# Slot order of the grouped-convolution phase changed from group-major to half-major, with the matching waits for window reload, weight load, projection and output reuse

A Trainium2 kernel in raw Bass, reviewed for correctness before it was run.

## The reference

~~~python
import numpy as np
import jax
import jax.numpy as jnp
def _softmax(x, axis=-1):
    return jax.nn.softmax(x, axis=axis)
def _gelu(x):
    return jax.nn.gelu(x, approximate=True)
def _silu(x):
    return jax.nn.silu(x)
def _sigmoid(x):
    return jax.nn.sigmoid(x)
def _layernorm(x, axis=-1, eps=1e-05):
    m = jnp.mean(x, axis=axis, keepdims=True)
    v = jnp.var(x, axis=axis, keepdims=True)
    return (x - m) / jnp.sqrt(v + eps)
def _scatter_add(tgt, idx, src, axis=0):
    return tgt.at[idx].add(src)
def _segment_sum(src, seg, n):
    return jax.ops.segment_sum(src, seg, n)
kernel_name = 'mk_conv_seq_d2_conv_nchw1024_r2_0e93b4'
def setup_inputs(seed: int=0):
    np.random.seed(seed)
    _w = jnp.asarray
    def _rec_inputs():
        import jax
        import jax.numpy as jnp
        _gk = jax.random.key(seed)
        x = -0.0003929 + 0.9999 * jax.random.normal(jax.random.fold_in(_gk, 1), (16, 512, 32, 32), jnp.float32)
        return x
    x = _rec_inputs()
    def _L0_conv_setup():
        import jax, jax.numpy as jnp
        import numpy as np
        NUM_MODELS = 32
        IN_CHANNELS = 16
        HIDDEN = 64
        B, H, W = (16, 32, 32)
        def _perceive(x):
            b, mc, h, w = x.shape
            padded = jnp.pad(x, ((0, 0), (0, 0), (1, 1), (1, 1)))
            shifts = [x]
            for r in (-1, 0, 1):
                for c in (-1, 0, 1):
                    if r == 0 and c == 0:
                        continue
                    shifts.append(padded[:, :, r + 1:r + 1 + h, c + 1:c + 1 + w])
            return jnp.concatenate(shifts, axis=1)
        key = jax.random.key(seed)
        k1, k2, k3, k4, k5 = jax.random.split(key, 5)
        M, C, Hd = (NUM_MODELS, IN_CHANNELS, HIDDEN)
        x = jax.random.normal(k1, (B, M * C, H, W), dtype=jnp.float32)
        w1 = jax.random.normal(k2, (M, Hd, 9 * C), dtype=jnp.float32) * 0.05
        b1 = jax.random.normal(k3, (M * Hd,), dtype=jnp.float32) * 0.05
        w2 = jax.random.normal(k4, (M, C, Hd), dtype=jnp.float32) * 0.05
        b2 = jax.random.normal(k5, (M * C,), dtype=jnp.float32) * 0.05
        return {'x': x, 'w1': w1, 'b1': b1, 'w2': w2, 'b2': b2}
    _L0_conv_all = _L0_conv_setup()
    _L0_conv_in = {k: v for k, v in _L0_conv_all.items() if k in ('w1', 'b1', 'w2', 'b2')}
    del _L0_conv_all
    def _L1_conv_setup():
        import jax, jax.numpy as jnp
        import numpy as np
        C = 512
        CI = 128
        BN_EPS = 1e-05
        key = jax.random.key(seed)
        ks = jax.random.split(key, 12)
        B, H, W = (16, 32, 32)
        xavier = lambda k, o, i: jax.random.uniform(k, (o, i), jnp.float32, -np.sqrt(6.0 / (o + i)), np.sqrt(6.0 / (o + i)))
        return {'x': jax.random.normal(ks[0], (B, C, H, W), jnp.float32), 'theta_w': xavier(ks[1], CI, C), 'theta_b': jnp.zeros((CI,), jnp.float32), 'phi_w': xavier(ks[2], CI, C), 'phi_b': jnp.zeros((CI,), jnp.float32), 'g_w': xavier(ks[3], CI, C), 'g_b': jnp.zeros((CI,), jnp.float32), 'w_w': xavier(ks[4], C, CI), 'w_b': jnp.zeros((C,), jnp.float32), 'bn_gamma': jax.random.normal(ks[5], (C,), jnp.float32) * 0.1 + 1.0, 'bn_beta': jax.random.normal(ks[6], (C,), jnp.float32) * 0.1, 'bn_mean': jax.random.normal(ks[7], (C,), jnp.float32) * 0.1, 'bn_var': jax.random.uniform(ks[8], (C,), jnp.float32, 0.5, 1.5)}
    _L1_conv_all = _L1_conv_setup()
    _L1_conv_in = {k: v for k, v in _L1_conv_all.items() if k in ('theta_w', 'theta_b', 'phi_w', 'phi_b', 'g_w', 'g_b', 'w_w', 'w_b', 'bn_gamma', 'bn_beta', 'bn_mean', 'bn_var')}
    del _L1_conv_all
    return {'x': x, 'L0_conv_w1': _L0_conv_in['w1'], 'L0_conv_b1': _L0_conv_in['b1'], 'L0_conv_w2': _L0_conv_in['w2'], 'L0_conv_b2': _L0_conv_in['b2'], 'L1_conv_theta_w': _L1_conv_in['theta_w'], 'L1_conv_theta_b': _L1_conv_in['theta_b'], 'L1_conv_phi_w': _L1_conv_in['phi_w'], 'L1_conv_phi_b': _L1_conv_in['phi_b'], 'L1_conv_g_w': _L1_conv_in['g_w'], 'L1_conv_g_b': _L1_conv_in['g_b'], 'L1_conv_w_w': _L1_conv_in['w_w'], 'L1_conv_w_b': _L1_conv_in['w_b'], 'L1_conv_bn_gamma': _L1_conv_in['bn_gamma'], 'L1_conv_bn_beta': _L1_conv_in['bn_beta'], 'L1_conv_bn_mean': _L1_conv_in['bn_mean'], 'L1_conv_bn_var': _L1_conv_in['bn_var']}
def reference(x, L0_conv_w1, L0_conv_b1, L0_conv_w2, L0_conv_b2, L1_conv_theta_w, L1_conv_theta_b, L1_conv_phi_w, L1_conv_phi_b, L1_conv_g_w, L1_conv_g_b, L1_conv_w_w, L1_conv_w_b, L1_conv_bn_gamma, L1_conv_bn_beta, L1_conv_bn_mean, L1_conv_bn_var):
    import jax
    import jax.numpy as jnp
    def _L0_conv_ref(x, w1, b1, w2, b2):
        import jax, jax.numpy as jnp
        import numpy as np
        NUM_MODELS = 32
        IN_CHANNELS = 16
        HIDDEN = 64
        B, H, W = (16, 32, 32)
        def _perceive(x):
            b, mc, h, w = x.shape
            padded = jnp.pad(x, ((0, 0), (0, 0), (1, 1), (1, 1)))
            shifts = [x]
            for r in (-1, 0, 1):
                for c in (-1, 0, 1):
                    if r == 0 and c == 0:
                        continue
                    shifts.append(padded[:, :, r + 1:r + 1 + h, c + 1:c + 1 + w])
            return jnp.concatenate(shifts, axis=1)
        M, C, Hd = (NUM_MODELS, IN_CHANNELS, HIDDEN)
        b, _, h, w = x.shape
        perception = _perceive(x)
        per_g = perception.reshape(b, M, 9 * C, h, w)
        hdn = jnp.einsum('bmchw,mdc->bmdhw', per_g, w1) + b1.reshape(1, M, Hd, 1, 1)
        hdn = jax.nn.relu(hdn)
        dx = jnp.einsum('bmdhw,mcd->bmchw', hdn, w2) + b2.reshape(1, M, C, 1, 1)
        return x + dx.reshape(b, M * C, h, w)
    def _L1_conv_ref(x, theta_w, theta_b, phi_w, phi_b, g_w, g_b, w_w, w_b, bn_gamma, bn_beta, bn_mean, bn_var):
        import jax, jax.numpy as jnp
        import numpy as np
        C = 512
        CI = 128
        BN_EPS = 1e-05
        B, Cc, H, W = x.shape
        N = H * W
        xf = x.reshape(B, Cc, N)
        theta = jnp.einsum('oc,bcn->bno', theta_w, xf) + theta_b
        phi = jnp.einsum('oc,bcn->bon', phi_w, xf) + phi_b[:, None]
        g = jnp.einsum('oc,bcn->bno', g_w, xf) + g_b
        attn = jax.nn.softmax(jnp.einsum('bno,bom->bnm', theta, phi), axis=-1)
        y = jnp.einsum('bnm,bmo->bno', attn, g)
        z = jnp.einsum('co,bno->bcn', w_w, y) + w_b[None, :, None]
        inv = bn_gamma / jnp.sqrt(bn_var + BN_EPS)
        z = (z - bn_mean[None, :, None]) * inv[None, :, None] + bn_beta[None, :, None]
        return z.reshape(B, Cc, H, W) + x
    def _gn(v, G=32, eps=1e-05):
        B_, C_, H_, W_ = v.shape
        g = v.reshape(B_, G, C_ // G, H_, W_)
        m = jnp.mean(g, axis=(2, 3, 4), keepdims=True)
        s = jnp.var(g, axis=(2, 3, 4), keepdims=True)
        return ((g - m) / jnp.sqrt(s + eps)).reshape(v.shape)
    def _ln_c(v, eps=1e-06):
        m = jnp.mean(v, axis=1, keepdims=True)
        s = jnp.var(v, axis=1, keepdims=True)
        return (v - m) / jnp.sqrt(s + eps)
    def _ln_t(v, eps=1e-05):
        m = jnp.mean(v, axis=-1, keepdims=True)
        s = jnp.var(v, axis=-1, keepdims=True)
        return (v - m) / jnp.sqrt(s + eps)
    def _to_tokens(v):
        B_, C_, H_, W_ = v.shape
        return v.reshape(B_, C_, H_ * W_).transpose(0, 2, 1)
    def _from_tokens(t, like):
        B_, C_, H_, W_ = like.shape
        return t.transpose(0, 2, 1).reshape(B_, C_, H_, W_)
    x = _L0_conv_ref(x, L0_conv_w1, L0_conv_b1, L0_conv_w2, L0_conv_b2)
    x = _L1_conv_ref(x, L1_conv_theta_w, L1_conv_theta_b, L1_conv_phi_w, L1_conv_phi_b, L1_conv_g_w, L1_conv_g_b, L1_conv_w_w, L1_conv_w_b, L1_conv_bn_gamma, L1_conv_bn_beta, L1_conv_bn_mean, L1_conv_bn_var)
    return x
_drawn_inputs = setup_inputs
def setup_inputs(seed=0):
    import zlib
    import numpy as np
    out = dict(_drawn_inputs(seed))
    spreads = {'L1_conv_theta_b': (0.0, 0.1),
     'L1_conv_phi_b': (0.0, 0.1),
     'L1_conv_g_b': (0.0, 0.1),
     'L1_conv_w_b': (0.0, 0.1)}
    factors = {}
    for name, (base, spread) in spreads.items():
        noise = np.random.default_rng([zlib.crc32(name.encode()), seed]).standard_normal(out[name].shape)
        drawn = base * np.exp(spread * noise) if base else spread * noise
        out[name] = jnp.asarray(drawn.astype(out[name].dtype))
    for name, factor in factors.items():
        out[name] = (out[name] * factor).astype(out[name].dtype)
    return out
~~~

## The kernel before

This version passed the check below.

~~~python
import concourse.bass as bass
from concourse import mybir
from contextlib import ExitStack
F32 = mybir.dt.float32
F32R = mybir.dt.float32r
ALU = mybir.AluOpType
ACT = mybir.ActivationFunctionType
AX = mybir.AxisListType
P = 128
BATCH, CHANNELS, SIDE = 16, 512, 32
PIXELS = SIDE * SIDE
PITCH = SIDE + 1
PADDED = PITCH * (SIDE + 2) + 2
BLOCKS = CHANNELS // P
HALF = PIXELS // 2
HALF_ROWS = SIDE // 2
HIDDEN, MODEL_CH, WINDOW = 64, 16, 144
MODELS = 32
PAIRS = MODELS // 2
GROUPS = BLOCKS
GROUP_PAIRS = PAIRS // GROUPS
SLOTS = 2 * GROUPS
SHIFTS = [(0, 0)] + [(r, c) for r in (-1, 0, 1) for c in (-1, 0, 1) if (r, c) != (0, 0)]
QBLOCKS = PIXELS // P
QUARTER = 2 * P
QUARTERS = PIXELS // QUARTER
ROWS_HELD = 4
BN_EPS = 1e-5
UNIT = 32
UNITS = CHANNELS // UNIT
PAIR_UNITS = 2 * WINDOW // UNIT
FIRST, SECOND = 0, 1
INSIDE_ONE = UNITS - P // UNIT
def offset(shift):
    dr, dc = SHIFTS[shift]
    return dr * PITCH + dc
def first_unit(p, which):
    return PAIR_UNITS * p + (0 if which == FIRST else 5)
def shared_unit(p):
    return PAIR_UNITS * p + 4
CROSSING = sorted(first_unit(p, which) for p in range(PAIRS) for which in (FIRST, SECOND)
                  if first_unit(p, which) % UNITS > INSIDE_ONE)
WINDOWS = INSIDE_ONE + 1 + len(CROSSING)
def window_of(unit):
    r = unit % UNITS
    return r if r <= INSIDE_ONE else INSIDE_ONE + 1 + CROSSING.index(unit)
def plain_of(unit):
    return unit % UNITS // 4 * 4
def window_dmas(w):
    return 1 if w <= INSIDE_ONE else 2
FIRST_READ = {}
LAST_GROUP = {}
for _g in range(GROUPS):
    for _q in range(GROUP_PAIRS):
        for _which in (FIRST, SECOND):
            _w = window_of(first_unit(GROUP_PAIRS * _g + _q, _which))
            FIRST_READ.setdefault(_w, (_g, "main", _q))
            LAST_GROUP[_w] = _g
    for _q in range(GROUP_PAIRS):
        _w = plain_of(shared_unit(GROUP_PAIRS * _g + _q))
        FIRST_READ.setdefault(_w, (_g, "shared", _q))
        LAST_GROUP[_w] = _g
for _g in range(GROUPS):
    LAST_GROUP[4 * _g] = max(LAST_GROUP[4 * _g], _g)
READ_ORDER = list(FIRST_READ)
def conv_attention(nc, x, w_mains, w_shareds, w2_pairs, proj_t, ww, per_channel, out):
    with ExitStack() as ctx:
        def sb(name, shape, dt=F32):
            return ctx.enter_context(nc.sbuf_tensor(name, shape, dt))
        def sem(name):
            return ctx.enter_context(nc.semaphore(name))
        windows = sb("windows", [P, WINDOWS, PADDED])
        x1 = sb("x1", [P, BLOCKS, PIXELS])
        x1_hi = sb("x1_hi", [P, BLOCKS, PIXELS], F32R)
        x1_lo = sb("x1_lo", [P, BLOCKS, PIXELS], F32R)
        hidden = sb("hidden", [P, GROUP_PAIRS, HALF])
        w_main = sb("w_main", [P, PAIRS, 2, HIDDEN])
        w_shared = sb("w_shared", [P, GROUPS, 2 * HIDDEN])
        w2s = sb("w2s", [P, PAIRS, 2 * MODEL_CH])
        wp_hi = sb("wp_hi", [P, 3, BLOCKS, P], F32R)
        wp_lo = sb("wp_lo", [P, 3, BLOCKS, P], F32R)
        ww_hi = sb("ww_hi", [P, CHANNELS], F32R)
        ww_lo = sb("ww_lo", [P, CHANNELS], F32R)
        arena = sb("arena", [P, 6 * PIXELS], F32R)
        probs = sb("probs", [P, 2, PIXELS])
        y_hi = sb("y_hi", [P, QUARTER], F32R)
        y_lo = sb("y_lo", [P, QUARTER], F32R)
        ident = sb("ident", [P, P])
        columns = sb("columns", [P, per_channel.shape[1]])
        b1s, b2s, pbs = columns[:, 0:16], columns[:, 16:20], columns[:, 20:23]
        bn = columns[:, 23:43].rearrange("p (v k) -> p v k", v=5)
        inv = sb("inv", [P, BLOCKS])
        shift = sb("shift", [P, BLOCKS])
        bn_a = sb("bn_a", [P, BLOCKS])
        bn_b = sb("bn_b", [P, BLOCKS])
        neg_max = sb("neg_max", [P, 2])
        row_sum = sb("row_sum", [P, ROWS_HELD])
        row_inv = sb("row_inv", [P, ROWS_HELD])
        def in_arena(at, blocks, cols):
            return arena[:, at * PIXELS:at * PIXELS + blocks * cols].rearrange("p (b c) -> p b c", b=blocks)
        tp_hi, tp_lo = in_arena(0, 2, PIXELS), in_arena(2, 2, PIXELS)
        g_hi, g_lo = in_arena(4, QBLOCKS, P), in_arena(5, QBLOCKS, P)
        pt_hi, pt_lo = (x1_lo[:, 2 * e:2 * e + 2, :].rearrange("p k n -> p (k n)").rearrange(
            "p (b c) -> p b c", b=QBLOCKS) for e in range(2))
        hidden_halves = hidden[:, :, :].rearrange("p q n -> p (q n)").rearrange("p (s n) -> p s n", s=2)
        softmax_rows = [probs[:, 0, :], probs[:, 1, :], hidden_halves[:, 0, :], hidden_halves[:, 1, :]]
        g_t = hidden_halves[:, 1, :]
        probs_flat = probs[:, :, :].rearrange("p e n -> p (e n)")
        wp_raw = probs_flat[:, 0:3 * BLOCKS * P].rearrange("p (w k o) -> p w k o", w=3, k=BLOCKS)
        ww_raw = probs_flat[:, 3 * BLOCKS * P:4 * BLOCKS * P].rearrange("p (k o) -> p k o", k=BLOCKS)
        ps = ctx.enter_context(nc.psum_tensor("ps", [P, 8, HALF], F32))
        HIDDEN_BANKS, BANK_T, BANK_Y, BANK_DX = 6, 4, 6, 7
        WB, GAMMA, BETA, MEAN, VAR = range(5)
        def hidden_bank(s, q):
            return (GROUP_PAIRS * s + q) % HIDDEN_BANKS
        def y_bank(j):
            return BANK_Y + j % 2
        def z_bank(j, v):
            return y_bank(j + 1 - v)
        score_banks = [ps[:, 0:2, :], ps[:, 2:4, :]]
        def shifted(image, shift_of, half):
            at = (1 + HALF_ROWS * half) * PITCH + 1 + offset(shift_of)
            return image[:, at:at + HALF_ROWS * PITCH].rearrange("p (h w) -> p h w", w=PITCH)[:, :, 0:SIDE]
        columns_loaded = sem("columns_loaded")
        w_main_loaded = [sem(f"w_main_loaded_{g}") for g in range(GROUPS)]
        w_shared_loaded = sem("w_shared_loaded")
        w2_loaded = sem("w2_loaded")
        w_l1_loaded = sem("w_l1_loaded")
        window_loaded = [sem(f"window_loaded_{w}") for w in range(WINDOWS)]
        ident_zero = sem("ident_zero")
        ident_ready = sem("ident_ready")
        wp_rounded = sem("wp_rounded")
        wp_split = sem("wp_split")
        bn_step = sem("bn_step")
        var_ready = sem("var_ready")
        std_ready = sem("std_ready")
        ww_scaled = sem("ww_scaled")
        ww_transposed = sem("ww_transposed")
        ww_rounded = sem("ww_rounded")
        ww_split = sem("ww_split")
        hidden_summed = sem("hidden_summed")
        hidden_ready = sem("hidden_ready")
        dx_summed = sem("dx_summed")
        x1_ready = sem("x1_ready")
        x1_rounded = sem("x1_rounded")
        x1_split = sem("x1_split")
        projected = sem("projected")
        proj_biased = sem("proj_biased")
        tp_split = sem("tp_split")
        scored = sem("scored")
        max_found = sem("max_found")
        exp_done = sem("exp_done")
        inv_done = sem("inv_done")
        normalized = sem("normalized")
        transposed = sem("transposed")
        t_rounded = sem("t_rounded")
        t_split = sem("t_split")
        y_summed = sem("y_summed")
        y_rounded = sem("y_rounded")
        y_split = sem("y_split")
        z_summed = sem("z_summed")
        out_added = sem("out_added")
        stored = [sem("stored_0"), sem("stored_1")]
        TH, PH, G = 0, 1, 2
        PROJECTIONS = [(0, TH, 2), (0, PH, 3), (1, PH, 6), (0, G, 4), (1, G, 5), (1, TH, 6)]
        def proj_step(half, w):
            return [p[:2] for p in PROJECTIONS].index((half, w))
        T_PER = 2 * (QBLOCKS + 1)
        SLOT_PAIRS = SLOTS * GROUP_PAIRS
        block = ctx.enter_context(nc.Block())
        @block.sync
        def _(sp):
            def load_window(n, w):
                if w <= INSIDE_ONE:
                    sp.dma_start(windows[:, w, :], x[n, w * UNIT:w * UNIT + P, :]).then_inc(window_loaded[w], 16)
                    return
                unit = CROSSING[w - INSIDE_ONE - 1]
                s, r = divmod(unit, UNITS)
                rows = (UNITS - r) * UNIT
                sp.dma_start(windows[0:rows, w, :], x[n, r * UNIT:CHANNELS, :]).then_inc(window_loaded[w], 16)
                delta = offset(s + 1) - offset(s)
                a, b = max(0, -delta), min(PADDED, PADDED - delta)
                sp.dma_start(windows[rows:P, w, a:b], x[n, 0:P - rows, a + delta:b + delta]
                             ).then_inc(window_loaded[w], 16)
            def load_freed(n, grp):
                sp.wait_ge(hidden_summed, ((n - 1) * SLOTS + 2 * grp + 2) * GROUP_PAIRS)
                for w in READ_ORDER:
                    if LAST_GROUP[w] == grp:
                        if w == 4 * grp:
                            sp.wait_ge(x1_ready, (n - 1) * SLOTS + 2 * grp + 2)
                        load_window(n, w)
            def store_quarter(n, j):
                sp.wait_ge(out_added, n * 8 + 2 * j + 2)
                sp.dma_start(out[n, :, j * QUARTER:(j + 1) * QUARTER].rearrange("(k p) n -> p k n", p=P),
                             x1[:, :, j * QUARTER:(j + 1) * QUARTER]).then_inc(stored[j // 2], 16)
            def batch(n, has_next, has_second):
                if has_next:
                    load_freed(n + 1, GROUPS - 1)
                for j in range(QUARTERS):
                    store_quarter(n, j)
                if has_second:
                    for grp in range(GROUPS - 1):
                        load_freed(n + 2, grp)
            def load_w_main(grp):
                pairs = slice(GROUP_PAIRS * grp, GROUP_PAIRS * (grp + 1))
                sp.dma_start(w_main[:, pairs, :, :], w_mains[:, pairs]).then_inc(w_main_loaded[grp], 16)
            load_w_main(0)
            for w in READ_ORDER:
                if FIRST_READ[w] == (0, "shared", 0):
                    sp.dma_start(w_shared[:, :, :], w_shareds).then_inc(w_shared_loaded, 16)
                    sp.dma_start(columns[:, :], per_channel).then_inc(columns_loaded, 16)
                if FIRST_READ[w][0] == 0:
                    load_window(0, w)
            sp.dma_start(w2s[:, :, :], w2_pairs).then_inc(w2_loaded, 16)
            for grp in range(1, GROUPS):
                load_w_main(grp)
                for w in READ_ORDER:
                    if FIRST_READ[w][0] == grp:
                        load_window(0, w)
            for w in range(3):
                sp.dma_start(wp_raw[:, w, :, :], proj_t[w].rearrange("(k p) o -> p k o", p=P)).then_inc(w_l1_loaded, 16)
            sp.dma_start(ww_raw, ww.rearrange("(k p) o -> p k o", p=P)).then_inc(w_l1_loaded, 16)
            for grp in range(GROUPS - 1):
                load_freed(1, grp)
            with sp.Fori(0, BATCH - 2) as n:
                batch(n, True, True)
            batch(BATCH - 2, True, False)
            batch(BATCH - 1, False, False)
            for s in stored:
                sp.wait_ge(s, 16 * 2 * BATCH)
        W_L1_DMAS = 4
        @block.tensor
        def _(pe):
            mm = nc.tensor.matmul
            def await_window(n, w, grp, kind, q):
                if FIRST_READ[w] == (grp, kind, q):
                    pe.wait_ge(window_loaded[w], (n + 1) * window_dmas(w) * 16)
            def await_bank(n, s, q):
                i = GROUP_PAIRS * s + q
                if i >= HIDDEN_BANKS:
                    pe.wait_ge(hidden_ready, n * SLOT_PAIRS + i - HIDDEN_BANKS + 1)
                elif not (isinstance(n, int) and n == 0):
                    if s == 0:
                        pe.wait_ge(exp_done, (n - 1) * QBLOCKS + QBLOCKS - 1 + q // 2)
                    elif q == 0:
                        pe.wait_ge(t_split, n * T_PER)
            def hidden_main(n, s, q):
                grp, half = divmod(s, 2)
                p = GROUP_PAIRS * grp + q
                await_bank(n, s, q)
                for which in (FIRST, SECOND):
                    unit = first_unit(p, which)
                    w = window_of(unit)
                    if half == 0:
                        await_window(n, w, grp, "main", q)
                    rows = slice(HIDDEN * which, HIDDEN * (which + 1))
                    mm(ps[rows, hidden_bank(s, q), :], w_main[:, p, which, :],
                       shifted(windows[:, w, :], unit // UNITS, half), start=True, stop=False, skip_group_check=True)
            def hidden_shared(n, s):
                grp, half = divmod(s, 2)
                if half == 0:
                    for q in range(GROUP_PAIRS):
                        await_window(n, plain_of(shared_unit(GROUP_PAIRS * grp + q)), grp, "shared", q)
                for q in range(GROUP_PAIRS):
                    unit = shared_unit(GROUP_PAIRS * grp + q)
                    rows = slice(UNIT * q, UNIT * (q + 1))
                    mm(ps[:, hidden_bank(s, q), :], w_shared[rows, grp, :],
                       shifted(windows[rows, plain_of(unit), :], unit // UNITS, half), start=False, stop=True,
                       skip_group_check=True).then_inc(hidden_summed, 1)
            def dx(n, s):
                pe.wait_ge(hidden_ready, n * SLOT_PAIRS + (s + 1) * GROUP_PAIRS)
                if s > 0:
                    pe.wait_ge(x1_ready, n * SLOTS + s)
                elif not (isinstance(n, int) and n == 0):
                    pe.wait_ge(out_added, n * 8)
                for q in range(GROUP_PAIRS):
                    last = mm(ps[32 * q:32 * q + 32, BANK_DX, :], w2s[:, s // 2 * GROUP_PAIRS + q, :],
                              hidden[:, q, :], start=True, stop=True)
                last.then_inc(dx_summed, 1)
            def project(n, half, w, blocks):
                step = proj_step(half, w)
                bank = ps[:, PROJECTIONS[step][2], :]
                cols = slice(half * HALF, (half + 1) * HALF)
                for k in blocks:
                    mm(bank, wp_hi[:, w, k, :], x1_hi[:, k, cols], start=(k == 0), stop=False)
                    mm(bank, wp_hi[:, w, k, :], x1_lo[:, k, cols], start=False, stop=False)
                    last = mm(bank, wp_lo[:, w, k, :], x1_hi[:, k, cols], start=False, stop=(k == BLOCKS - 1))
                if blocks[-1] == BLOCKS - 1:
                    last.then_inc(projected, 1)
            def scores(n, i):
                if i == 0:
                    pe.wait_ge(tp_split, n * 4 + 3)
                if i == QBLOCKS // 2:
                    pe.wait_ge(tp_split, n * 4 + 4)
                if i >= 2:
                    pe.wait_ge(exp_done, n * QBLOCKS + i - 1)
                rows = slice(i * P, (i + 1) * P)
                for half in range(2):
                    bank, cols = ps[:, 2 * (i % 2) + half, :], slice(half * HALF, (half + 1) * HALF)
                    mm(bank, tp_hi[:, TH, rows], tp_hi[:, PH, cols], start=True, stop=False)
                    mm(bank, tp_hi[:, TH, rows], tp_lo[:, PH, cols], start=False, stop=False)
                    last = mm(bank, tp_lo[:, TH, rows], tp_hi[:, PH, cols], start=False, stop=True)
                last.then_inc(scored, 1)
            def transpose(n, tau):
                for u in range(2):
                    if tau == 0:
                        src = g_t
                        if u == 0:
                            pe.wait_ge(proj_biased, n * 6 + 5)
                    else:
                        if u == 0:
                            pe.wait_ge(normalized, n * QBLOCKS + tau)
                        pe.wait_ge(t_split, n * T_PER + 2 * (tau - 1) + u + 1)
                        src = softmax_rows[(tau - 1) % ROWS_HELD]
                    for v in range(4):
                        c = (4 * u + v) * P
                        last = nc.tensor.transpose(ps[:, BANK_T + u, v * P:(v + 1) * P], src[:, c:c + P], ident[:, :])
                    last.then_inc(transposed, 1)
            def attend(n, j):
                if j > 0:
                    pe.wait_ge(out_added, n * 8 + 2 * j - 1)
                bank = ps[:, y_bank(j), 0:QUARTER]
                for m in range(QBLOCKS):
                    if m % 4 == 0:
                        pe.wait_ge(t_split, n * T_PER + 2 * (2 * j + 2) + m // 4 + 1)
                    mm(bank, g_hi[:, m, :], pt_hi[:, m, :], start=(m == 0), stop=False)
                    mm(bank, g_hi[:, m, :], pt_lo[:, m, :], start=False, stop=False)
                    last = mm(bank, g_lo[:, m, :], pt_hi[:, m, :], start=False, stop=(m == QBLOCKS - 1))
                last.then_inc(y_summed, 1)
            def output(n, j, v):
                if v == 0:
                    pe.wait_ge(y_rounded, n * QUARTERS + j + 1)
                    if j > 0:
                        pe.wait_ge(out_added, n * 8 + 2 * j)
                places = [ps[:, z_bank(j, v), e * QUARTER:(e + 1) * QUARTER] for e in range(2)]
                for e in range(2):
                    c = slice((2 * v + e) * P, (2 * v + e + 1) * P)
                    mm(places[e], ww_hi[:, c], y_hi[:, :], start=(e == 0), stop=False, skip_group_check=True)
                    mm(places[e], ww_lo[:, c], y_hi[:, :], start=False, stop=False, skip_group_check=True)
                if v == 0:
                    pe.wait_ge(y_split, n * QUARTERS + j + 1)
                for e in range(2):
                    c = slice((2 * v + e) * P, (2 * v + e + 1) * P)
                    last = mm(places[e], ww_hi[:, c], y_lo[:, :], start=False, stop=True, skip_group_check=True)
                last.then_inc(z_summed, 1)
            def end_slot(n, s):
                dx(n, s - 1)
                hidden_shared(n, s)
            def image_slot(n, s):
                for q in range(GROUP_PAIRS):
                    hidden_main(n, s, q)
                end_slot(n, s)
            def batch(n, has_next):
                early, late = range(BLOCKS - 1), range(BLOCKS - 1, BLOCKS)
                pe.wait_ge(x1_split, n * SLOTS + 2 * (BLOCKS - 2) + 1)
                project(n, 0, TH, early)
                project(n, 0, PH, early)
                dx(n, SLOTS - 1)
                pe.wait_ge(x1_split, n * SLOTS + SLOTS - 1)
                project(n, 0, TH, late)
                project(n, 0, PH, late)
                project(n, 1, PH, early)
                pe.wait_ge(x1_split, n * SLOTS + SLOTS)
                project(n, 1, PH, late)
                project(n, 0, G, range(BLOCKS))
                project(n, 1, G, range(BLOCKS))
                scores(n, 0)
                transpose(n, 0)
                scores(n, 1)
                project(n, 1, TH, range(BLOCKS))
                for i in range(QBLOCKS):
                    j = i // 2
                    if i % 2 == 0:
                        if i + 2 < QBLOCKS:
                            scores(n, i + 2)
                        elif has_next:
                            hidden_main(n + 1, 0, 0)
                            hidden_main(n + 1, 0, 1)
                        if j > 0:
                            attend(n, j - 1)
                        transpose(n, i + 1)
                    else:
                        if j > 0:
                            output(n, j - 1, 0)
                        if i + 2 < QBLOCKS:
                            scores(n, i + 2)
                        elif has_next:
                            hidden_main(n + 1, 0, 2)
                            hidden_main(n + 1, 0, 3)
                        transpose(n, i + 1)
                        if j > 0:
                            output(n, j - 1, 1)
                if has_next:
                    hidden_shared(n + 1, 0)
                attend(n, QUARTERS - 1)
                if has_next:
                    hidden_main(n + 1, 1, 0)
                    hidden_main(n + 1, 1, 1)
                output(n, QUARTERS - 1, 0)
                output(n, QUARTERS - 1, 1)
                if has_next:
                    hidden_main(n + 1, 1, 2)
                    hidden_main(n + 1, 1, 3)
                    end_slot(n + 1, 1)
                    for s in range(2, SLOTS):
                        image_slot(n + 1, s)
            pe.wait_ge(w_main_loaded[0], 16)
            for q in range(GROUP_PAIRS):
                hidden_main(0, 0, q)
            pe.wait_ge(w_shared_loaded, 16)
            hidden_shared(0, 0)
            pe.wait_ge(w2_loaded, 16)
            for s in range(1, SLOTS):
                if s % 2 == 0:
                    pe.wait_ge(w_main_loaded[s // 2], 16)
                image_slot(0, s)
            pe.wait_ge(ident_ready, 1)
            pe.wait_ge(ww_scaled, BLOCKS)
            for k in range(BLOCKS):
                last = nc.tensor.transpose(ps[:, BANK_Y, k * P:(k + 1) * P], ww_raw[:, k, :], ident[:, :])
            last.then_inc(ww_transposed, 1)
            pe.wait_ge(wp_split, 1)
            pe.wait_ge(ww_split, 1)
            with pe.Fori(0, BATCH - 1) as n:
                batch(n, True)
            batch(BATCH - 1, False)
        @block.scalar
        def _(act):
            activation = nc.scalar.activation
            def relu(n, s, q):
                act.wait_ge(hidden_summed, (n * SLOTS + s) * GROUP_PAIRS + q + 1)
                column = s // 2 * GROUP_PAIRS + q
                activation(hidden[:, q, :], ps[:, hidden_bank(s, q), :], ACT.Relu,
                           bias=b1s[:, column:column + 1]).then_inc(hidden_ready, 1)
            def round_x1(n, s):
                grp, half = divmod(s, 2)
                act.wait_ge(x1_ready, n * SLOTS + s + 1)
                cols = slice(half * HALF, (half + 1) * HALF)
                nc.scalar.copy(x1_hi[:, grp, cols], x1[:, grp, cols]).then_inc(x1_rounded, 1)
            def bias_projection(n, half, w):
                step = proj_step(half, w)
                act.wait_ge(projected, n * 6 + step + 1)
                cols = slice(half * HALF, (half + 1) * HALF)
                dst = g_t[:, cols] if w == G else tp_hi[:, w, cols]
                activation(dst, ps[:, PROJECTIONS[step][2], :], ACT.Identity,
                           bias=pbs[:, w:w + 1]).then_inc(proj_biased, 1)
            def exp_rows(n, i):
                act.wait_ge(max_found, n * QBLOCKS + i + 1)
                if i >= ROWS_HELD:
                    act.wait_ge(transposed, n * T_PER + 2 * (i - ROWS_HELD) + 4)
                e = slice(i % ROWS_HELD, i % ROWS_HELD + 1)
                activation(softmax_rows[i % ROWS_HELD], score_banks[i % 2], ACT.Exp,
                           bias=neg_max[:, i % 2:i % 2 + 1], accum_out=row_sum[:, e]).then_inc(exp_done, 1)
            def round_transposed(n, tau):
                for u in range(2):
                    act.wait_ge(transposed, n * T_PER + 2 * tau + u + 1)
                    src = ps[:, BANK_T + u, :].rearrange("p (m n) -> p m n", m=4)
                    if tau == 0:
                        dst = g_hi[:, 4 * u:4 * u + 4, :]
                    else:
                        if u == 0 and tau >= 3 and tau % 2 == 1:
                            act.wait_ge(y_summed, n * QUARTERS + (tau - 1) // 2)
                        c = (tau - 1) % 2 * P
                        dst = pt_hi[:, 4 * u:4 * u + 4, c:c + P]
                    nc.scalar.copy(dst, src).then_inc(t_rounded, 1)
            def round_y(n, j):
                act.wait_ge(y_summed, n * QUARTERS + j + 1)
                if j > 0:
                    act.wait_ge(z_summed, n * 8 + 2 * j)
                nc.scalar.copy(y_hi[:, :], ps[:, y_bank(j), 0:QUARTER]).then_inc(y_rounded, 1)
            def image_slot(n, s):
                for q in range(GROUP_PAIRS):
                    relu(n, s, q)
                round_x1(n, s - 1)
            def batch(n, has_next):
                bias_projection(n, 0, TH)
                bias_projection(n, 0, PH)
                round_x1(n, SLOTS - 1)
                bias_projection(n, 1, PH)
                bias_projection(n, 0, G)
                bias_projection(n, 1, G)
                round_transposed(n, 0)
                exp_rows(n, 0)
                exp_rows(n, 1)
                bias_projection(n, 1, TH)
                for i in range(QBLOCKS):
                    j = i // 2
                    if i % 2 == 0 and j > 0:
                        if i + 2 < QBLOCKS:
                            exp_rows(n, i + 2)
                        round_y(n, j - 1)
                        round_transposed(n, i + 1)
                    else:
                        round_transposed(n, i + 1)
                        if i + 2 < QBLOCKS:
                            exp_rows(n, i + 2)
                if has_next:
                    for q in range(GROUP_PAIRS):
                        relu(n + 1, 0, q)
                round_y(n, QUARTERS - 1)
                if has_next:
                    for s in range(1, SLOTS):
                        image_slot(n + 1, s)
            act.wait_ge(var_ready, 1)
            nc.scalar.sqrt(bn_b[:, :], bn_a[:, :]).then_inc(std_ready, 1)
            nc.scalar.preload_act_table(ACT.Exp)
            for q in range(GROUP_PAIRS):
                relu(0, 0, q)
            for s in range(1, SLOTS):
                image_slot(0, s)
            act.wait_ge(w_l1_loaded, 16 * W_L1_DMAS)
            nc.scalar.copy(wp_hi[:, :, :, :], wp_raw).then_inc(wp_rounded, 1)
            act.wait_ge(ww_transposed, 1)
            nc.scalar.copy(ww_hi[:, :], ps[:, BANK_Y, :]).then_inc(ww_rounded, 1)
            with act.Fori(0, BATCH - 1) as n:
                batch(n, True)
            batch(BATCH - 1, False)
        @block.vector
        def _(dve):
            stt = nc.vector.scalar_tensor_tensor
            def sum_x1(n, s):
                grp, half = divmod(s, 2)
                dve.wait_ge(dx_summed, n * SLOTS + s + 1)
                stt(out=x1[:, grp, half * HALF:(half + 1) * HALF].rearrange("p (h w) -> p h w", w=SIDE),
                    in0=ps[:, BANK_DX, :].rearrange("p (h w) -> p h w", w=SIDE), scalar=b2s[:, grp:grp + 1],
                    in1=shifted(windows[:, 4 * grp, :], 0, half), op0=ALU.add, op1=ALU.add).then_inc(x1_ready, 1)
            def split_x1(n, s):
                grp, half = divmod(s, 2)
                cols = slice(half * HALF, (half + 1) * HALF)
                dve.wait_ge(x1_rounded, n * SLOTS + s + 1)
                nc.vector.tensor_tensor(x1_lo[:, grp, cols], x1[:, grp, cols], x1_hi[:, grp, cols].bitcast(F32),
                                        ALU.subtract).then_inc(x1_split, 1)
            def split_projection(n, half, w):
                step = proj_step(half, w)
                dve.wait_ge(proj_biased, n * 6 + step + 1)
                cols = slice(half * HALF, (half + 1) * HALF)
                stt(out=tp_lo[:, w, cols], in0=ps[:, PROJECTIONS[step][2], :], scalar=pbs[:, w:w + 1],
                    in1=tp_hi[:, w, cols].bitcast(F32), op0=ALU.add, op1=ALU.subtract).then_inc(tp_split, 1)
            def find_max(n, i):
                dve.wait_ge(scored, n * QBLOCKS + i + 1)
                nc.vector.tensor_reduce(neg_max[:, i % 2:i % 2 + 1], score_banks[i % 2], op=ALU.max, axis=AX.XY,
                                        negate=True).then_inc(max_found, 1)
            def invert_sum(n, i):
                e = slice(i % ROWS_HELD, i % ROWS_HELD + 1)
                dve.wait_ge(exp_done, n * QBLOCKS + i + 1)
                nc.vector.reciprocal(row_inv[:, e], row_sum[:, e]).then_inc(inv_done, 1)
            def split_transposed(n, tau):
                for u in range(2):
                    dve.wait_ge(t_rounded, n * T_PER + 2 * tau + u + 1)
                    src = ps[:, BANK_T + u, :].rearrange("p (m n) -> p m n", m=4)
                    if tau == 0:
                        hi, lo = (t[:, 4 * u:4 * u + 4, :] for t in (g_hi, g_lo))
                    else:
                        c = (tau - 1) % 2 * P
                        hi, lo = (t[:, 4 * u:4 * u + 4, c:c + P] for t in (pt_hi, pt_lo))
                    nc.vector.tensor_tensor(lo, src, hi.bitcast(F32), ALU.subtract).then_inc(t_split, 1)
            def split_y(n, j):
                dve.wait_ge(y_rounded, n * QUARTERS + j + 1)
                nc.vector.tensor_tensor(y_lo[:, :], ps[:, y_bank(j), 0:QUARTER], y_hi[:, :].bitcast(F32),
                                        ALU.subtract).then_inc(y_split, 1)
            def add_out(n, j, v):
                dve.wait_ge(z_summed, n * 8 + 2 * j + v + 1)
                for e in range(2):
                    k = 2 * v + e
                    place = x1[:, k, j * QUARTER:(j + 1) * QUARTER]
                    last = stt(out=place, in0=ps[:, z_bank(j, v), e * QUARTER:(e + 1) * QUARTER],
                               scalar=shift[:, k:k + 1], in1=place, op0=ALU.add, op1=ALU.add)
                last.then_inc(out_added, 1)
            def batch(n, has_next):
                split_projection(n, 0, TH)
                split_projection(n, 0, PH)
                sum_x1(n, SLOTS - 1)
                split_x1(n, SLOTS - 1)
                split_projection(n, 1, PH)
                find_max(n, 0)
                split_transposed(n, 0)
                invert_sum(n, 0)
                find_max(n, 1)
                invert_sum(n, 1)
                split_projection(n, 1, TH)
                find_max(n, 2)
                split_transposed(n, 1)
                for i in range(1, QBLOCKS):
                    j = i // 2
                    if i + 1 < QBLOCKS:
                        invert_sum(n, i + 1)
                    if i % 2 == 1 and j > 0:
                        add_out(n, j - 1, 0)
                    if i + 2 < QBLOCKS:
                        find_max(n, i + 2)
                    if i % 2 == 0 and j > 0:
                        split_y(n, j - 1)
                    split_transposed(n, i + 1)
                    if i % 2 == 1 and j > 0:
                        add_out(n, j - 1, 1)
                split_y(n, QUARTERS - 1)
                add_out(n, QUARTERS - 1, 0)
                add_out(n, QUARTERS - 1, 1)
                if has_next:
                    dve.wait_ge(stored[0], (n + 1) * 32)
                    sum_x1(n + 1, 0)
                    split_x1(n + 1, 0)
                    dve.wait_ge(stored[1], (n + 1) * 32)
                    for s in range(1, SLOTS - 1):
                        sum_x1(n + 1, s)
                        split_x1(n + 1, s)
            steps = [0]
            def chain(instruction):
                steps[0] += 1
                instruction.then_inc(bn_step, 1)
                dve.wait_ge(bn_step, steps[0])
            tt, ts = nc.vector.tensor_tensor, nc.vector.tensor_scalar
            dve.wait_ge(columns_loaded, 16)
            ts(bn_a[:, :], bn[:, VAR, :], BN_EPS, None, ALU.add).then_inc(var_ready, 1)
            dve.wait_ge(std_ready, 1)
            chain(nc.vector.reciprocal(inv[:, :], bn_b[:, :]))
            chain(tt(bn_b[:, :], inv[:, :], inv[:, :], ALU.mult))
            chain(tt(bn_b[:, :], bn_b[:, :], bn_a[:, :], ALU.mult))
            chain(ts(bn_b[:, :], bn_b[:, :], -0.5, 1.5, ALU.mult, ALU.add))
            chain(tt(inv[:, :], inv[:, :], bn_b[:, :], ALU.mult))
            chain(tt(inv[:, :], inv[:, :], bn[:, GAMMA, :], ALU.mult))
            chain(tt(shift[:, :], bn[:, WB, :], bn[:, MEAN, :], ALU.subtract))
            chain(tt(shift[:, :], shift[:, :], inv[:, :], ALU.mult))
            chain(tt(shift[:, :], shift[:, :], bn[:, BETA, :], ALU.add))
            for s in range(SLOTS - 1):
                sum_x1(0, s)
                split_x1(0, s)
            dve.wait_ge(w_l1_loaded, 16 * W_L1_DMAS)
            for k in range(BLOCKS):
                ts(ww_raw[:, k, :], ww_raw[:, k, :], inv[:, k:k + 1], None, ALU.mult).then_inc(ww_scaled, 1)
            dve.wait_ge(wp_rounded, 1)
            tt(wp_lo[:, :, :, :], wp_raw, wp_hi[:, :, :, :].bitcast(F32), ALU.subtract).then_inc(wp_split, 1)
            dve.wait_ge(ww_rounded, 1)
            tt(ww_lo[:, :], ps[:, BANK_Y, :], ww_hi[:, :].bitcast(F32), ALU.subtract).then_inc(ww_split, 1)
            with dve.Fori(0, BATCH - 1) as n:
                batch(n, True)
            batch(BATCH - 1, False)
        @block.gpsimd
        def _(pool):
            def normalize(n, i):
                pool.wait_ge(inv_done, n * QBLOCKS + i + 1)
                rows, e = softmax_rows[i % ROWS_HELD], slice(i % ROWS_HELD, i % ROWS_HELD + 1)
                nc.gpsimd.tensor_tensor(rows, rows, row_inv[:, e].to_broadcast([P, PIXELS]),
                                        ALU.mult).then_inc(normalized, 1)
            def batch(n):
                for i in range(QBLOCKS):
                    normalize(n, i)
            nc.gpsimd.memset(ident[:, :], 0.0).then_inc(ident_zero, 1)
            pool.wait_ge(ident_zero, 1)
            nc.gpsimd.affine_select(out=ident[:, :], in_=ident[:, :], compare_op=ALU.not_equal, fill=1.0, base=0,
                                    pattern=[[-1, P]], channel_multiplier=1).then_inc(ident_ready, 1)
            with pool.Fori(0, BATCH) as n:
                batch(n)
def kernel(x, L0_conv_w1, L0_conv_b1, L0_conv_w2, L0_conv_b2, L1_conv_theta_w, L1_conv_theta_b, L1_conv_phi_w,
           L1_conv_phi_b, L1_conv_g_w, L1_conv_g_b, L1_conv_w_w, L1_conv_w_b, L1_conv_bn_gamma, L1_conv_bn_beta,
           L1_conv_bn_mean, L1_conv_bn_var):
    import numpy as np
    import concourse.bacc as bacc
    from concourse.bass_utils import run_bass_kernel_spmd
    x = np.asarray(x)
    padded = np.zeros((BATCH, CHANNELS, PADDED), x.dtype)
    padded[:, :, :PITCH * (SIDE + 2)].reshape(BATCH, CHANNELS, SIDE + 2, PITCH)[:, :, 1:1 + SIDE, 1:] = x
    w1 = np.asarray(L0_conv_w1).transpose(0, 2, 1)
    w_mains = np.zeros((P, PAIRS, 2, HIDDEN), w1.dtype)
    w_shareds = np.zeros((P, GROUPS, 2 * HIDDEN), w1.dtype)
    for p in range(PAIRS):
        grp, q = divmod(p, GROUP_PAIRS)
        w_mains[:, p, FIRST] = w1[2 * p, :P]
        w_mains[:, p, SECOND] = w1[2 * p + 1, WINDOW - P:]
        w_shareds[UNIT * q:UNIT * q + UNIT // 2, grp, :HIDDEN] = w1[2 * p, P:]
        w_shareds[UNIT * q + UNIT // 2:UNIT * (q + 1), grp, HIDDEN:] = w1[2 * p + 1, :WINDOW - P]
    w2 = np.asarray(L0_conv_w2).transpose(0, 2, 1).reshape(MODELS // 2, 2, HIDDEN, MODEL_CH)
    w2_pairs = np.zeros((2, HIDDEN, MODELS // 2, 2, MODEL_CH), w2.dtype)
    for model in range(2):
        w2_pairs[model, :, :, model] = w2[:, model].transpose(1, 0, 2)
    arrays = {
        "x": padded,
        "w_mains": w_mains,
        "w_shareds": w_shareds,
        "w2_pairs": w2_pairs.reshape(P, MODELS // 2, 2 * MODEL_CH),
        "proj_t": np.stack([np.asarray(w).T for w in (L1_conv_theta_w, L1_conv_phi_w, L1_conv_g_w)]),
        "ww": np.asarray(L1_conv_w_w),
        "per_channel": np.concatenate([np.asarray(v).reshape(-1, P) for v in (
            L0_conv_b1, L0_conv_b2, L1_conv_theta_b, L1_conv_phi_b, L1_conv_g_b, L1_conv_w_b, L1_conv_bn_gamma,
            L1_conv_bn_beta, L1_conv_bn_mean, L1_conv_bn_var)]).T,
    }
    arrays = {name: np.ascontiguousarray(a) for name, a in arrays.items()}
    nc = bacc.Bacc("TRN2", target_bir_lowering=False, num_devices=1)
    aps = {name: nc.dram_tensor(f"in_{name}", a.shape, mybir.dt.from_np(a.dtype), kind="ExternalInput").ap()
           for name, a in arrays.items()}
    out = nc.dram_tensor("out", (BATCH, CHANNELS, PIXELS), F32, kind="ExternalOutput").ap()
    conv_attention(nc, out=out, **aps)
    r = run_bass_kernel_spmd(nc, [{f"in_{name}": a for name, a in arrays.items()}], core_ids=[0])
    return r.results[0]["out"].reshape(x.shape)
~~~

## The change

The eight convolution slots of an image now run all four channel groups of the first image half, then all four of the second half. The whole first half of `x1` is therefore ready after four slots, so the first theta and phi projections can run over all four blocks in one go before the last `dx`. The slot index arithmetic on PE, ACT and the vector engine changes from `divmod(s, 2)` to `divmod(s, GROUPS)`. The reload, weight and store waits are restated for the new slot numbers.

~~~diff
--- before.py
+++ after.py
@@ -182,13 +182,13 @@
                 a, b = max(0, -delta), min(PADDED, PADDED - delta)
                 sp.dma_start(windows[rows:P, w, a:b], x[n, 0:P - rows, a + delta:b + delta]
                              ).then_inc(window_loaded[w], 16)
             def load_freed(n, grp):
-                sp.wait_ge(hidden_summed, ((n - 1) * SLOTS + 2 * grp + 2) * GROUP_PAIRS)
+                sp.wait_ge(hidden_summed, ((n - 1) * SLOTS + GROUPS + grp + 1) * GROUP_PAIRS)
                 for w in READ_ORDER:
                     if LAST_GROUP[w] == grp:
                         if w == 4 * grp:
-                            sp.wait_ge(x1_ready, (n - 1) * SLOTS + 2 * grp + 2)
+                            sp.wait_ge(x1_ready, (n - 1) * SLOTS + GROUPS + grp + 1)
                         load_window(n, w)
             def store_quarter(n, j):
                 sp.wait_ge(out_added, n * 8 + 2 * j + 2)
                 sp.dma_start(out[n, :, j * QUARTER:(j + 1) * QUARTER].rearrange("(k p) n -> p k n", p=P),
@@ -244,9 +244,9 @@
                         pe.wait_ge(exp_done, (n - 1) * QBLOCKS + QBLOCKS - 1 + q // 2)
                     elif q == 0:
                         pe.wait_ge(t_split, n * T_PER)
             def hidden_main(n, s, q):
-                grp, half = divmod(s, 2)
+                half, grp = divmod(s, GROUPS)
                 p = GROUP_PAIRS * grp + q
                 await_bank(n, s, q)
                 for which in (FIRST, SECOND):
                     unit = first_unit(p, which)
@@ -256,9 +256,9 @@
                     rows = slice(HIDDEN * which, HIDDEN * (which + 1))
                     mm(ps[rows, hidden_bank(s, q), :], w_main[:, p, which, :],
                        shifted(windows[:, w, :], unit // UNITS, half), start=True, stop=False, skip_group_check=True)
             def hidden_shared(n, s):
-                grp, half = divmod(s, 2)
+                half, grp = divmod(s, GROUPS)
                 if half == 0:
                     for q in range(GROUP_PAIRS):
                         await_window(n, plain_of(shared_unit(GROUP_PAIRS * grp + q)), grp, "shared", q)
                 for q in range(GROUP_PAIRS):
@@ -273,9 +273,9 @@
                     pe.wait_ge(x1_ready, n * SLOTS + s)
                 elif not (isinstance(n, int) and n == 0):
                     pe.wait_ge(out_added, n * 8)
                 for q in range(GROUP_PAIRS):
-                    last = mm(ps[32 * q:32 * q + 32, BANK_DX, :], w2s[:, s // 2 * GROUP_PAIRS + q, :],
+                    last = mm(ps[32 * q:32 * q + 32, BANK_DX, :], w2s[:, s % GROUPS * GROUP_PAIRS + q, :],
                               hidden[:, q, :], start=True, stop=True)
                 last.then_inc(dx_summed, 1)
             def project(n, half, w, blocks):
                 step = proj_step(half, w)
@@ -351,15 +351,13 @@
                     hidden_main(n, s, q)
                 end_slot(n, s)
             def batch(n, has_next):
                 early, late = range(BLOCKS - 1), range(BLOCKS - 1, BLOCKS)
-                pe.wait_ge(x1_split, n * SLOTS + 2 * (BLOCKS - 2) + 1)
-                project(n, 0, TH, early)
-                project(n, 0, PH, early)
+                pe.wait_ge(x1_split, n * SLOTS + GROUPS)
+                project(n, 0, TH, range(BLOCKS))
+                project(n, 0, PH, range(BLOCKS))
                 dx(n, SLOTS - 1)
                 pe.wait_ge(x1_split, n * SLOTS + SLOTS - 1)
-                project(n, 0, TH, late)
-                project(n, 0, PH, late)
                 project(n, 1, PH, early)
                 pe.wait_ge(x1_split, n * SLOTS + SLOTS)
                 project(n, 1, PH, late)
                 project(n, 0, G, range(BLOCKS))
@@ -410,10 +408,10 @@
             pe.wait_ge(w_shared_loaded, 16)
             hidden_shared(0, 0)
             pe.wait_ge(w2_loaded, 16)
             for s in range(1, SLOTS):
-                if s % 2 == 0:
-                    pe.wait_ge(w_main_loaded[s // 2], 16)
+                if s < GROUPS:
+                    pe.wait_ge(w_main_loaded[s], 16)
                 image_slot(0, s)
             pe.wait_ge(ident_ready, 1)
             pe.wait_ge(ww_scaled, BLOCKS)
             for k in range(BLOCKS):
@@ -428,13 +426,13 @@
         def _(act):
             activation = nc.scalar.activation
             def relu(n, s, q):
                 act.wait_ge(hidden_summed, (n * SLOTS + s) * GROUP_PAIRS + q + 1)
-                column = s // 2 * GROUP_PAIRS + q
+                column = s % GROUPS * GROUP_PAIRS + q
                 activation(hidden[:, q, :], ps[:, hidden_bank(s, q), :], ACT.Relu,
                            bias=b1s[:, column:column + 1]).then_inc(hidden_ready, 1)
             def round_x1(n, s):
-                grp, half = divmod(s, 2)
+                half, grp = divmod(s, GROUPS)
                 act.wait_ge(x1_ready, n * SLOTS + s + 1)
                 cols = slice(half * HALF, (half + 1) * HALF)
                 nc.scalar.copy(x1_hi[:, grp, cols], x1[:, grp, cols]).then_inc(x1_rounded, 1)
             def bias_projection(n, half, w):
@@ -518,15 +516,15 @@
         @block.vector
         def _(dve):
             stt = nc.vector.scalar_tensor_tensor
             def sum_x1(n, s):
-                grp, half = divmod(s, 2)
+                half, grp = divmod(s, GROUPS)
                 dve.wait_ge(dx_summed, n * SLOTS + s + 1)
                 stt(out=x1[:, grp, half * HALF:(half + 1) * HALF].rearrange("p (h w) -> p h w", w=SIDE),
                     in0=ps[:, BANK_DX, :].rearrange("p (h w) -> p h w", w=SIDE), scalar=b2s[:, grp:grp + 1],
                     in1=shifted(windows[:, 4 * grp, :], 0, half), op0=ALU.add, op1=ALU.add).then_inc(x1_ready, 1)
             def split_x1(n, s):
-                grp, half = divmod(s, 2)
+                half, grp = divmod(s, GROUPS)
                 cols = slice(half * HALF, (half + 1) * HALF)
                 dve.wait_ge(x1_rounded, n * SLOTS + s + 1)
                 nc.vector.tensor_tensor(x1_lo[:, grp, cols], x1[:, grp, cols], x1_hi[:, grp, cols].bitcast(F32),
                                         ALU.subtract).then_inc(x1_split, 1)
@@ -597,12 +595,13 @@
                 add_out(n, QUARTERS - 1, 0)
                 add_out(n, QUARTERS - 1, 1)
                 if has_next:
                     dve.wait_ge(stored[0], (n + 1) * 32)
-                    sum_x1(n + 1, 0)
-                    split_x1(n + 1, 0)
+                    for s in range(GROUPS):
+                        sum_x1(n + 1, s)
+                        split_x1(n + 1, s)
                     dve.wait_ge(stored[1], (n + 1) * 32)
-                    for s in range(1, SLOTS - 1):
+                    for s in range(GROUPS, SLOTS - 1):
                         sum_x1(n + 1, s)
                         split_x1(n + 1, s)
             steps = [0]
             def chain(instruction):
~~~

## The check

The check is the build for the chip, then a run in the instruction-level simulator with its race detector on. The run must end, and the outputs must be finite and agree with the reference within bounds. The ways it can end:

A. it passes
B. a data race: two accesses to the same memory (SBUF, PSUM or DRAM) that nothing orders, a PSUM bank conflict among them
C. a semaphore race: a wait that different increments can meet, or an increment or clear that is not ordered with a wait and can change what the wait sees
D. deadlock or hang: instructions wait on each other for ever, whether the build finds the cycle, the simulator stops, or the run times out
E. NaN or inf turns up in an output or on the way
F. wrong values: finite, but they differ from the reference by more than the check allows
G. a read of memory that was never written or still holds another tile's data, or an access out of bounds
H. the build refuses the kernel: no space, an operand or instruction that the hardware rules do not allow, or a check of the builder such as low-precision accumulation
I. the chip stops the program with an error

## The review, before the run

**Indices.** Slot `s` now means `half, grp = divmod(s, GROUPS)`. `hidden_main`, `hidden_shared`, `sum_x1`, `split_x1` and `round_x1` all use it. `dx` and `relu` use `s % GROUPS * GROUP_PAIRS + q`, which parses as `(s % 4) * 4 + q`. These agree.

**Weights and first reads.** Half 0 covers groups 0 to 3 in slots 0 to 3. `await_window` under `half == 0` and `w_main_loaded[s]` for `s < GROUPS` therefore come before every read.

**Projections.** `x1_split >= n*8+4` covers half 0 of all blocks. The waits for `+7` and `+8` cover half 1. `projected` still rises in `PROJECTIONS` order. Banks 2 and 3 were last used by slot 6, and `dx(n, 6)` has already waited for its relus. Safe.

**`x1` against stores.** Slots 0 to 3 write columns 0 to 511 after `stored[0]`, and later slots write the rest after `stored[1]`. Safe.

**`x1_lo` / `pt` alias.** `split_x1(n+1, 0)` follows `add_out(n, 3, 1)` on the vector queue, hence follows the last `attend`. Safe.

**`hidden` and bank 7.** `relu` of slot s waits for `hidden_summed`, which follows `dx(s-1)`. `dx(s)` waits for `x1_ready >= n*8+s`. Safe.

**Deadlock.** Reloads for image n+1 need only slots of image n. Slot 1 of n+1 needs group 1 windows, which are issued before the stores of n. No cycle found.

**Window reload.** This deserves the least trust. A window has two kinds of reader: PE, and for windows 0, 4, 8 and 12 also the vector engine through `in1=shifted(windows[:, 4 * grp, :], 0, half)`. `load_freed` waits for `x1_ready` only under `if w == 4 * grp`. It therefore protects window 4g only when `LAST_GROUP[4g] == g`.

Working out the units:
- Window 0 is last read by group 3.
- Window 4 is last read by group 2, through the shared units 85 and 103 of pairs 9 and 11.
- Window 8 is last read by group 3.
- Window 12 is last read by group 3.

Windows 0, 4 and 8 therefore get no `x1_ready` wait of their own, and windows 0 and 4 rely on transitive order through PE. `hidden_shared(s)` follows `dx(s-1)`, which waits for `x1_ready >= n*8+s-1`. So `hidden_summed` for slot s proves `sum_x1` only for slots up to s-2.

Before the change, `load_freed(·, 2)` waited for slot 5, which proves slots 0 to 3. Group 1's `sum_x1` calls were slots 2 and 3, so window 4 was covered exactly.

After the change:
- `load_freed(·, 2)` waits for slot `GROUPS + 2` = 6, for example `hidden_summed >= 28` for image 0. That proves `sum_x1` for slots 0 to 4.
- Group 1's second `sum_x1` is slot 5, which is not covered.
- `READ_ORDER` puts window 4 before 6 and the crossing windows, so its DMA is the first issued after the wait.
- The test `w == 4 * grp` is `4 == 8`, so there is no `x1_ready` wait.
- The earlier `load_freed` calls for groups 0 and 1 contain no window equal to `4 * grp` either, so SP has learned nothing from the vector engine about slot 5.
- ACT adds nothing. The relus of slot 5 that `dx(5)` awaits precede `round_x1(4)`, and that waits only for `x1_ready` 5.

The DMA write of `windows[:, 4, :]` for the next image and the vector read in `sum_x1(n, 5)` are thus unordered. The Trainium skill's architecture overview says engines run independently unless a semaphore joins them. Four matmuls of `hidden_shared(6)` give the read time to finish, so values would probably be right. That is timing, not order.

Window 8 escapes: window 12 precedes it in `READ_ORDER` and waits for `x1_ready` +8. Window 0 needs only slot 4, and slot 7 proves slots 0 to 5.

**Numerics.** The same products are summed in the same k order, so results should not change.

A 9%, B 84%, C 2%, D 2%, E 0.5%, F 1.5%, G 0.5%, H 0.3%, I 0.2%

Forecast: B

## The result

The version failed with a data race.

~~~text
RaceCondition: Single-core race (core 0)
WRITE(windows) without proper synchronization with prior op READ(windows) which is DVE instruction #21, but this WRITE is only synchronized with DVE instructions through #19. The current op is SDMA packets on HWDGE queue of SP (qSPDynamicHW) engines 0,1,2,3,4,5,6,7,8,9,10,11,12,13,14,15 (#45 on engine 0).
Prior Instruction I-2226 : DVE TensorScalarPtr wait:S[dx_summed]>=6 out=[dt.float32@x1_set+1536:[[4096, 128], [1, 512]]] in=[dt.float32@ps_set+3584:[[4096, 128], [1, 512]], dt.float32@columns_set+17:[[43, 128], [1, 1]], dt.float32@windows_set+5058:[[21356, 128], [33, 16], [1, 32]]] op0=AluOpType.add reverse0=False op1=AluOpType.add reverse1=False apply_transpose=False is_tensor_scalar_addr=False is_scalar_tensor_tensor=True is_tensor_tensor_scan=False negate_second_output=False  update:S[x1_ready]++1
Current Instruction I-100 :  SP DMACopy wait:S[hidden_summed]>=28 out=[dt.float32@windows_set+4496:[[21356, 128], [1, 1124]]] in=[dt.float32@in_x_set+719360:[[1124, 128], [1, 1124]]] queue=qSPDynamicHW mode=Copy oob_is_err=True cce_op=AluOpType.bypass single_packet=False ant_dge_precooked=True  update:S[window_loaded_4]+=16
~~~

## The repair

A later version passed the same check. Against the failing version:

~~~diff
--- before.py
+++ after.py
@@ -186,8 +186,8 @@
                 sp.wait_ge(hidden_summed, ((n - 1) * SLOTS + GROUPS + grp + 1) * GROUP_PAIRS)
                 for w in READ_ORDER:
                     if LAST_GROUP[w] == grp:
-                        if w == 4 * grp:
-                            sp.wait_ge(x1_ready, (n - 1) * SLOTS + GROUPS + grp + 1)
+                        if w % 4 == 0 and w <= INSIDE_ONE:
+                            sp.wait_ge(x1_ready, (n - 1) * SLOTS + GROUPS + w // 4 + 1)
                         load_window(n, w)
             def store_quarter(n, j):
                 sp.wait_ge(out_added, n * 8 + 2 * j + 2)
~~~

## Why

**The fault.** `windows[:, 4, :]` has a reader on the vector engine as well as on PE: `in1=shifted(windows[:, 4 * grp, :], 0, half)` in `sum_x1`, for group 1. The reload in `load_freed` waits for that reader only under `if w == 4 * grp`, where `grp` is the group that last reads the window on PE.

Window 4 is last read by group 2, through the shared units 85 and 103. The test is therefore `4 == 8`, and no `x1_ready` wait is issued. What remains is the wait on `hidden_summed`, which speaks for PE and reaches this image's sums on the vector engine no further than the `x1_ready` wait in `dx` (the path through ACT's relus and `round_x1` proves less).

**The arithmetic.** PE runs `dx(n, s - 1)` before `hidden_shared(n, s)`. `dx` waits with `pe.wait_ge(x1_ready, n * SLOTS + s)`. So the `hidden_summed` of slot s proves `sum_x1` for slots 0 to s-2 of that image.

- Before the change, group 2 waited for slot 5, which proves slots 0 to 3. Group 1's sums were slots 2 and 3, so the missing wait did no harm.
- After the change, group 2 waits for `GROUPS + 2` = 6, which proves slots 0 to 4. Group 1's sums are now slots 1 and 5, so slot 5 is uncovered.

**The tool's message.**
- The write waits for `S[hidden_summed]>=28`, which is (4 + 2 + 1) * 4, so group 2 in `load_freed(1, 2)`. Its offset 4496 is 4 * 1124, the start of window 4.
- The read waits for `S[dx_summed]>=6`, so slot 5 of image 0. It writes `x1_set+1536`, which is block 1, second half. Its input offset 5058 is 4496 + 17 * 33 + 1, the second half of window 4.
- The vector queue holds ten batch-norm instructions, then `sum_x1` and `split_x1` alternately. Counting from 1 and leaving waits out, #19 is `sum_x1(0, 4)` and #21 is `sum_x1(0, 5)`. This agrees with "synchronized with DVE instructions through #19".

**The repair.** The condition becomes `w % 4 == 0 and w <= INSIDE_ONE`, which selects every window that `sum_x1` reads: 0, 4, 8 and 12. The threshold now uses `w // 4`, the group whose `sum_x1` reads the window, in place of `grp`.

For window 4 the wait is `x1_ready` +6, which includes slot 5. The read has then finished before SP issues the DMA. This cures the race in every image, because the threshold moves with `n`.

The other values are +5 for window 0, +7 for window 8 and +8 for window 12. Window 12's is unchanged. Windows 0 and 8 were already ordered: slot 7's `hidden_summed` proves slots 0 to 5, and window 8 is issued after window 12 and its wait. For those two the new waits only make the order explicit.

The bound `w <= INSIDE_ONE` matters. Window 16 is a crossing window reloaded with group 2, and without the bound it would wait for +9, a sum of the next image. That sum needs window 0, which SP reloads later, so SP would block (not run).

The rest of the change (weights, biases, projections, store waits) has nothing to do with the failure, and the repair leaves it alone.

**Not settled.** The failing run stopped at this race, so nothing shows whether its values would have been right.

## On a chip

Harm is possible: if the vector engine fell so far behind that the DMA's data landed before the read, `sum_x1` would add pixels of the next image to the second half of block 1, giving wrong values without an error. The Trainium skill's architecture overview calls unsynchronised access to the same memory by independent engines a real hazard. Nothing shown measures whether the DMA would ever overtake this read.

## The review in hindsight

The forecast was right, and the review named the exact pair: the DMA into `windows[:, 4, :]` and `sum_x1(n, 5)`. The deciding step was to list the readers of each window separately for PE and the vector engine, and then turn the PE semaphore into a claim about the other engine: "`hidden_summed` for slot s proves `sum_x1` only for slots up to s-2". With that, the old and new slot numbers of group 1 (2 and 3, then 1 and 5) could be set against slots 0 to 3 and 0 to 4. It even gave the value 28 that the tool printed.

It also closed the side paths before concluding: the order within `READ_ORDER`, the earlier `load_freed` calls, and the route through ACT.

There is one small flaw. "Four matmuls of `hidden_shared(6)` give the read time to finish" is an estimate that leaves out `split_x1(n, 4)`, which stands in front of `sum_x1(n, 5)` on the vector queue and waits for `x1_rounded`. The remark did not affect the forecast.

## What to carry to other kernels

When a change reorders loop slots, list every engine that reads each reused buffer, and recompute what each wait proves about each of them. A semaphore raised by one engine covers another engine's read only as far as the waits between them reach, and that reach can cover a buffer exactly in one order and miss it by one slot in the next. Check that the guard for each reader is keyed to that reader: here the right index for the vector engine's wait was the window's group `w // 4`, not the group that happened to free the window on PE, while the `hidden_summed` wait for PE's own reads stays keyed to `grp`.
